# A change to a kernel

A Trainium2 kernel in raw Bass. Each change is traced through the code before it is run; then its result is given, and at the end why.

## The kernel

This version passes the check below. Parts that the changes do not touch are left out, as marked.

~~~python
import concourse.bass as bass
from concourse import mybir
from contextlib import ExitStack
def gnn_then_selected_lstm(
    nc: bass.Bass,
    x: bass.AP,
    src_main: bass.AP,
    src_tail: bass.AP,
    dst_main: bass.AP,
    dst_tail: bass.AP,
    ew_main: bass.AP,
    ew_tail: bass.AP,
    scalars: bass.AP,
    w_ih: bass.AP,
    w_hh: bass.AP,
    b_ih: bass.AP,
    b_hh: bass.AP,
    w_sel_state: bass.AP,
    w_sel_x: bass.AP,
    out: bass.AP,
):
    f32, f16, i32, u32 = mybir.dt.float32, mybir.dt.float16, mybir.dt.int32, mybir.dt.uint32
    ALU, ACT, AX = mybir.AluOpType, mybir.ActivationFunctionType, mybir.AxisListType
    P = 128
    N, D = x.shape
    RT = -(-N // P)
    NP = RT * P
    LAST = N - (RT - 1) * P
    KC = D // P
    S = w_sel_x.shape[2]
    G = 4
    SUB = D // P
    EC = src_main.shape[1]
    ET = src_tail.shape[0]
    ECP = -(-(EC + 1) // 2) * 2
    NN = NP * NP
    CW = NN // P + 1
    ITERS = 10
    COLS = [(c, min(512, NP - c)) for c in range(0, NP, 512)]
    TB = 250
    SG = S * G
    CHUNKS = (N // TB - 1) * SG
    TG = 25
    NBLK = N // TG
    EPS = 1e-5
    WARM = 5
    A, B = 11, 13
    GATE_SCALE = float(2 ** (A + B + 1))
    WB = 4
    WIT = S * KC * 2 // WB
    adj = [nc.dram_tensor(f"adjacency_{b}", (P * CW,), f32, kind="Internal").ap() for b in range(2)]
    gx_dram = nc.dram_tensor("gate_inputs", (SG, P, N, SUB), f32, kind="Internal").ap()
    lx_dram = nc.dram_tensor("logit_inputs", (NP, S), f32, kind="Internal").ap()
    pick_dram = nc.dram_tensor("guessed_sets", (NP,), i32, kind="Internal").ap()
    x1_dram = nc.dram_tensor("x1_rows", (NP, D), f32, kind="Internal").ap()
    ctx = ExitStack()
    with ctx:
        def sb(name, shape, dt, where=ctx):
            return where.enter_context(nc.sbuf_tensor(name, shape, dt))
        def sem(name):
            return ctx.enter_context(nc.semaphore(name))
        ident = sb("ident", [P, P], f32)
        ones = sb("ones", [P, P], f32)
        xT = sb("xT", [P, KC, NP], f32)
        scal = sb("scal", [1, 3 + S], f32)
        scal_b = sb("scal_b", [P, 3 + S], f32)
        ab = sb("ab", [P, 4], f32)
        stats = sb("stats", [P, RT, 6], f32)
        mv = sb("mv", [P, RT, 2], f32)
# ... lines 70 to 83 left out
        with ExitStack() as graph:
            X = sb("X", [P, RT, D], f32, graph)
            O0 = sb("O0", [P, RT, D], f32, graph)
            O1 = sb("O1", [P, RT, D], f32, graph)
            Adj = sb("Adj", [P, RT, NP], f32, graph)
            Adj1 = sb("Adj1", [P, CW], f32, graph)
            sim = sb("sim", [P, 2, NP], f32, graph)
            not_ident = sb("not_ident", [P, P], f32, graph)
            below = sb("below", [P, P], f32, graph)
            src_i = sb("src_i", [P, ECP], i32, graph)
            dst_i = sb("dst_i", [P, ECP], i32, graph)
            src_f = sb("src_f", [P, ECP], f32, graph)
            dst_f = sb("dst_f", [P, ECP], f32, graph)
            ew = sb("ew", [P, ECP], f32, graph)
            key = sb("key", [P, ECP], f32, graph)
            to_dump = sb("to_dump", [P, ECP], f32, graph)
            dump_i = sb("dump_i", [P, 1], i32, graph)
            dump_f = sb("dump_f", [P, 1], f32, graph)
            kdiag = sb("kdiag", [P, 2, P], f32, graph)
            same = sb("same", [P, 2, P], f32, graph)
            junk = sb("junk", [P, 2, P], f32, graph)
            earlier = sb("earlier", [P, 2], f32, graph)
            shift = sb("shift", [P, 2], f32, graph)
            total = sb("total", [P, 2, 1], f32, graph)
            where_ = sb("where_", [P, 2, 1], u32, graph)
            sumsq = sb("sumsq", [P, RT], f32, graph)
            den = sb("den", [P, RT], f32, graph)
            adn = sb("adn", [P, RT], f32, graph)
            bdn = sb("bdn", [P, RT], f32, graph)
        XB = Adj1[:, 0:RT * D].rearrange("p (t d) -> p t d", t=RT)
        WH = sb("WH", [P, S * KC, 2, 4, D], f16)
        with ExitStack() as project:
            wst = sb("wst", [P, WB, 2, D], f32, project)
            wih = sb("wih", [P, G, KC, D], f32, project)
            gstage = sb("gstage", [P, 2, TB, SUB], f32, project)
        gateT = sb("gateT", [P, G * SUB, 33], f32)
        gates = sb("gates", [P, G * SUB], f32)
        acts = sb("acts", [P, G * SUB + SUB], f32)
        cprod = sb("cprod", [P, 2 * SUB], f32)
        osig = sb("osig", [P, SUB], f32)
        tanc = sb("tanc", [P, SUB], f32)
        hfull = sb("hfull", [P, SUB], f32)
        hparts = sb("hparts", [P, SUB, 17], f16)
        lprod = sb("lprod", [P, S, 2 * SUB + 1], f32)
        lpart = sb("lpart", [P, S], f32)
        lmax = sb("lmax", [1, 1], f32)
        lmark = sb("lmark", [1, S], f32)
        pick = sb("pick", [1, 1], i32)
# ... lines 132 to 134 left out
        gx_next = sb("gx_next", [P, 2, TB, SUB], f32)
        lx_row = sb("lx_row", [1, NP, S], f32)
        pick_row = sb("pick_row", [1, NP], i32)
        x1_t = wih_next[:, 0:2, :, :].rearrange("p b k n -> p b (k n)")
        out_t = wih_next[:, 2:4, :, :].rearrange("p b k n -> p b (k n)")
        ps = ctx.enter_context(nc.psum_tensor("ps", [P, 8, 512], f32))
        gate_ps = ps[:, 0, :]
        logit_ps = ps[0:1, 1, 0:S]
        seal_ps = ps[0:1, 2, 0:1]
        unit_ps = ps[:, 3, 0:TB]
        x_in = sem("x_in")
        square_ready = sem("square_ready")
# ... lines 147 to 162 left out
        kd_ready = [sem(f"kd_ready{b}") for b in range(2)]
        kr_ready = [sem(f"kr_ready{b}") for b in range(2)]
        same_ready = [sem(f"same_ready{b}") for b in range(2)]
        earlier_ready = [sem(f"earlier_ready{b}") for b in range(2)]
        shift_ready = [sem(f"shift_ready{b}") for b in range(2)]
        total_mm = [sem(f"total_mm{b}") for b in range(2)]
        edge_out = [sem(f"edge_out{b}") for b in range(2)]
        places_ready = [sem(f"places_ready{b}") for b in range(2)]
        prop_ready = sem("prop_ready")
        scattered = [sem(f"scattered{b}") for b in range(2)]
        adj_in = sem("adj_in")
        adj_sum = sem("adj_sum")
        sim_mm = sem("sim_mm")
        sim_masked = sem("sim_masked")
        sim_exp = sem("sim_exp")
        adj_ready = sem("adj_ready")
        deg_mm = sem("deg_mm")
        prop_mm = sem("prop_mm")
        o_part = sem("o_part")
        o_ready = sem("o_ready")
        x1_ready = sem("x1_ready")
        x1_out = sem("x1_out")
        y_ready = sem("y_ready")
        lx_mm = sem("lx_mm")
        lx_ready = sem("lx_ready")
        lx_out = sem("lx_out")
        graph_free = sem("graph_free")
        wih_in = [sem(f"wih_in{g}") for g in range(G)]
        proj_mm = sem("proj_mm")
        proj_out = sem("proj_out")
        gx_stored = sem("gx_stored")
        whh_in = [sem(f"whh_in{b}") for b in range(WB)]
        whh_scaled = [sem(f"whh_scaled{b}") for b in range(WB)]
        whh_high = [sem(f"whh_high{b}") for b in range(WB)]
        whh_low = [sem(f"whh_low{b}") for b in range(WB)]
        wih_next_in = sem("wih_next_in")
        unit_mm = sem("unit_mm")
        unit_out = sem("unit_out")
# ... lines 201 to 230 left out
        EIT = ECP // 2
        NCH = len(COLS)
        TQ = [(q, min(4, RT - q)) for q in range(0, RT, 4)]
        NTQ = KC * len(TQ)
        block = ctx.enter_context(nc.Block())
        @block.sync
        def _(sp):
# ... lines 238 to 241 left out
            for b in range(2):
                sp.dma_start(adj[b].rearrange("(p n) -> p n", p=P), Adj1[:, :]).then_inc(adj_zeroed, 16)
            for b in range(2):
                sp.wait_ge(scattered[b], 16 * EIT)
            sp.dma_start(Adj[:, :, :], adj[0][0:NN].rearrange("(t p n) -> p t n", p=P, n=NP)).then_inc(adj_in, 16)
            sp.dma_start(Adj1[:, 0:RT * NP].rearrange("p (t n) -> p t n", t=RT),
                         adj[1][0:NN].rearrange("(t p n) -> p t n", p=P, n=NP)).then_inc(adj_in, 16)
            sp.wait_ge(x1_ready, 1)
            sp.dma_start(x1_dram.rearrange("(t p) d -> p t d", p=P), X[:, :, :]).then_inc(x1_out, 16)
# ... lines 251 to 257 left out
            def store(s, g):
                taken = sp.snap(s * (G * SUB) + (g * SUB + SUB + 8))
                landed = sp.snap(s * (16 * G) + (16 * g + 32))
                chunk = sp.snap(s * G + g)
                sp.wait_ge(proj_out, taken)
                sp.sem_inc(stage_seen, 1)
                sp.wait_ge(gx_stored, landed)
                sp.dma_start(gx_dram[bass.ds(chunk, 1), :, 0:TB, :].rearrange("a p t c -> p (a t c)"),
                             gstage[:, g % 2, :, :].rearrange("p t c -> p (t c)")).then_inc(gx_stored, 16)
# ... lines 267 to 284 left out
            def load_unit(c, u):
                sp.dma_start(wih_next[:, bass.ds(u, 1), :, :].rearrange("p a k n -> p (a k) n"),
                             w_units[:, bass.ds(c % SG, 1), :, bass.ds(u, 1), :].rearrange("p a k u n -> p (a k) (u n)")
                             ).then_inc(wih_next_in, 16)
            def store_chunk(c):
                sp.wait_ge(unit_out, sp.snap(c * SUB + (SUB + 1)))
                sp.wait_ge(gx_stored, sp.snap(c * 16 + 16 * (SG + 2)))
                sp.dma_start(gx_dram[bass.ds(c % SG, 1), :, bass.ds((c // SG) * TB + TB, TB), :].rearrange("a p t c -> p (a t c)"),
                             gx_next[:, bass.ds(c % 2, 1), :, :].rearrange("p a t c -> p (a t c)")).then_inc(gx_stored, 16)
# ... lines 294 to 315 left out
        def _(pool):
            pool.wait_ge(consts, 1)
            pool.affine_select(out=below[:, :], in_=ones[:, :], compare_op=ALU.is_gt, fill=0.0, base=0,
                               pattern=[[-1, P]], channel_multiplier=1).then_inc(masks, 1)
            pool.affine_select(out=not_ident[:, :], in_=ones[:, :], compare_op=ALU.not_equal, fill=0.0, base=0,
                               pattern=[[-1, P]], channel_multiplier=1).then_inc(masks, 1)
            pool.wait_ge(consts, 2)
            pool.affine_select(out=ident[:, :], in_=ident[:, :], compare_op=ALU.not_equal, fill=1.0, base=0,
                               pattern=[[-1, P]], channel_multiplier=1).then_inc(masks, 1)
            pool.iota(dump_i[:, :], pattern=[[0, 1]], base=NN, channel_multiplier=1).then_inc(masks, 1)
            last_word = pool.alloc_register("last_word")
            pool.reg_mov(last_word, P * CW - 1)
            pool.wait_ge(adj_zeroed, 32)
            for b in range(2):
                pool.sem_inc(places_free[b], 1)
            with pool.Fori(0, EIT) as i:
                n = pool.snap(i + 1)
                n16 = pool.snap(i * 16 + 16)
                for b in range(2):
                    pool.wait_ge(places_ready[b], n)
                    pool.wait_ge(edge_out[b], n)
                    pool.sem_inc(scatter_seen, 1)
                    pool.indirect_dma_start(
                        out=adj[b].rearrange("(n a) -> n a", a=1),
                        out_offset=bass.IndirectOffsetOnAxis(ap=where_[:, b, :], axis=0),
                        in_=total[:, b, :], in_offset=None, compute_op=ALU.add,
                        bounds_check=last_word, oob_is_err=True).then_inc(scattered[b], 16)
                for b in range(2):
                    pool.wait_ge(scattered[b], n16)
                    pool.sem_inc(places_free[b], 1)
            for b in range(WB):
                pool.sem_inc(whh_low[b], 1)
            with pool.Fori(0, WIT) as i:
                n = pool.snap(i + 1)
                for b in range(WB):
                    j = 2 * (b % 2)
                    chunk = bass.ds(i * (WB // 2) + b // 2, 1)
                    pool.wait_ge(whh_high[b], n)
                    pool.tensor_tensor(WH[:, chunk, 1, j:j + 2, :].rearrange("p a j n -> p (a j n)"),
                                       wst[:, b, :, :].rearrange("p j n -> p (j n)"),
                                       WH[:, chunk, 0, j:j + 2, :].rearrange("p a j n -> p (a j n)"),
                                       ALU.subtract).then_inc(whh_low[b], 1)
            pool.wait_ge(rows_in, 32)
            pool.wait_ge(lx_ready, 2)
            pool.tensor_copy(lprod[0:1, :, 2 * SUB], lx_row[0:1, 0, :]).then_inc(lx0_set, 1)
            def side_steps(t, n, n2):
                pool.wait_ge(lpart_ready, n)
                pool.tensor_copy(lprod[0:1, :, 2 * SUB:2 * SUB + 1].rearrange("a s c -> a (s c)"),
                                 lx_row[0:1, bass.ds(t + 1, 1), :].rearrange("a t s -> a (t s)")).then_inc(lx_next, 1)
                pool.wait_ge(h_full, n2)
                pool.tensor_copy(hist[:, :, bass.ds(t, 1)].rearrange("p s t -> p (s t)"), hfull[:, :]).then_inc(hist_free, 1)
            with pool.Fori(0, N) as t:
                side_steps(t, pool.snap(t + 1), pool.snap(t * 2 + 2))
        @block.scalar
        def _(act):
            chain = [0]
            def link(ins):
                chain[0] += 1
                ins.then_inc(a, 1)
                act.wait_ge(a, chain[0])
# ... lines 376 to 384 left out
            act.wait_ge(scal_mm, 2)
            act.activation(ab[:, 0:2], scal_b[:, 0:2], ACT.Exp).then_inc(ab_ready, 1)
            act.activation(ab[:, 2:3], scal_b[:, 2:3], ACT.Exp, scale=-2.0).then_inc(ab_ready, 1)
            def take_root(n):
                act.wait_ge(square_ready, n)
                act.activation(root[:, :], square[:, :], ACT.Sqrt).then_inc(root_ready, 1)
            take_root(1)
            take_root(2)
            def evacuate_transposes(first):
                for k in range(KC):
                    for q, (r0, m) in enumerate(TQ):
                        i = first + k * len(TQ) + q
                        act.wait_ge(trans_mm, i + 1)
                        act.activation(xT[:, k, r0 * P:(r0 + m) * P], ps[:, i % 8, 0:m * P], ACT.Copy).then_inc(trans_out, 1)
            evacuate_transposes(0)
            act.wait_ge(ab_ready, 3)
            for r in range(RT):
                for c, (c0, m) in enumerate(COLS):
                    act.wait_ge(sim_mm, NCH * r + c + 1)
                    if c0 <= r * P < c0 + m:
                        act.wait_ge(sim_masked, r + 1)
                    if r >= 2:
                        act.wait_ge(adj_ready, r - 1)
                    act.activation(sim[:, r % 2, c0:c0 + m], ps[:, 2 + 3 * (r % 2) + c, 0:m], ACT.Exp,
                                   scale=ab[:, 3:4]).then_inc(sim_exp, 1)
            take_root(3)
            evacuate_transposes(NTQ)
            act.wait_ge(x1_out, 16)
            act.wait_ge(graph_free, 1)
            w_v = w_hh.rearrange("p (c b n) -> p c b n", c=S * KC, b=2)
            def load_half(i, b):
                act.wait_ge(whh_low[b], act.snap(i + 1))
                act.dma_start(wst[:, b, :, :].rearrange("p j n -> p (j n)"),
                              w_v[:, bass.ds(i * (WB // 2) + b // 2, 1), b % 2, :].rearrange("p a n -> p (a n)")).then_inc(whh_in[b], 16)
            def split_halves(i, more):
                for b in range(WB):
                    j = 2 * (b % 2)
                    if b + 2 < WB:
                        load_half(i, b + 2)
                    elif more:
                        load_half(act.snap(i + 1), b + 2 - WB)
                    act.wait_ge(whh_in[b], act.snap(i * 16 + 16))
                    act.activation(wst[:, b, :, 0:3 * P], wst[:, b, :, 0:3 * P], ACT.Copy, scale=float(2 ** (A - 1))).then_inc(whh_scaled[b], 1)
                    act.activation(wst[:, b, :, 3 * P:D], wst[:, b, :, 3 * P:D], ACT.Copy, scale=float(2 ** A)).then_inc(whh_scaled[b], 1)
                    act.wait_ge(whh_scaled[b], act.snap(i * 2 + 2))
                    act.activation(WH[:, bass.ds(i * (WB // 2) + b // 2, 1), 0, j:j + 2, :].rearrange("p a j n -> p (a j n)"),
                                   wst[:, b, :, :].rearrange("p j n -> p (j n)"), ACT.Copy).then_inc(whh_high[b], 1)
            for b in range(2):
                load_half(act.snap(0), b)
            with act.Fori(0, WIT - 1) as i:
                split_halves(i, True)
            split_halves(act.snap(WIT - 1), False)
            act.activation(root[:, :], square[:, :], ACT.Tanh)
            def act_block(i, b, stored):
                act.wait_ge(gblk_in[b], act.snap(i * 16 + 16))
                with act.Fori(0, TG) as tl:
                    n = act.snap(i * (2 * TG) + tl + (b * TG + 1))
                    act.wait_ge(pick_ready, n)
                    act.sem_inc(pick_seen, 1)
                    r = act.value_load(pick[0:1, 0:1], min_val=1, max_val=S)
                    act.activation(gateT[:, :, 32:33].rearrange("p (g c) a -> p g (c a)", g=G),
                                   gblk[:, b, bass.ds(r * G - G, G), bass.ds(tl, 1), :].rearrange("p s t c -> p s (t c)"),
                                   ACT.Copy).then_inc(gx_set, 1)
                    act.wait_ge(gates_ready, n)
                    act.activation(acts[:, 0:G * SUB], gates[:, :], ACT.Tanh, scale=1.0 / GATE_SCALE).then_inc(acts_ready, 1)
# ... lines 450 to 473 left out
        def _(dve):
            chain = [0]
            def link(ins):
                chain[0] += 1
                ins.then_inc(v, 1)
                dve.wait_ge(v, chain[0])
            dve.memset(X[:, RT - 1, :], 0.0).then_inc(zero_set, 1)
            dve.memset(Adj1[:, :], 0.0).then_inc(zero_set, 1)
            dve.memset(ones[:, :], 1.0).then_inc(consts, 1)
            dve.memset(ident[:, :], 0.0).then_inc(consts, 1)
            dve.memset(src_i[:, :], 0)
            dve.memset(dst_i[:, :], 0)
# ... lines 486 to 488 left out
            dve.wait_ge(scal_mm, 1)
            dve.tensor_copy(scal_b[:, :], ps[:, 7, 0:3 + S]).then_inc(scal_mm, 1)
            dve.wait_ge(ab_ready, 2)
            dve.tensor_scalar(ab[:, 3:4], ab[:, 2:3], 0.25, None, ALU.mult).then_inc(ab_ready, 1)
            roots = [0]
            def inverse_root(to):
                roots[0] += 1
                dve.sem_inc(square_ready, 1)
                dve.wait_ge(root_ready, roots[0])
                link(dve.reciprocal(to[:, :], root[:, :]))
                link(dve.tensor_tensor(newton[:, :], to[:, :], to[:, :], ALU.mult))
                link(dve.tensor_tensor(newton[:, :], newton[:, :], square[:, :], ALU.mult))
                link(dve.tensor_scalar(newton[:, :], newton[:, :], -0.5, 1.5, ALU.mult, ALU.add))
                link(dve.tensor_tensor(to[:, :], to[:, :], newton[:, :], ALU.mult))
            def layernorm_stats():
                for r in range(RT):
                    dve.bn_stats(stats[:, r, :], X[:, r, :]).then_inc(v, 1)
                    chain[0] += 1
                dve.wait_ge(v, chain[0])
                for r in range(RT):
                    dve.bn_aggr(mv[:, r, :], stats[:, r, :]).then_inc(v, 1)
                    chain[0] += 1
                dve.wait_ge(v, chain[0])
                link(dve.tensor_scalar(square[:, :], mv[:, :, 1], EPS, None, ALU.add))
                inverse_root(rstd)
# ... lines 514 to 521 left out
            for r in range(RT):
                dve.tensor_scalar(O1[:, r, :], O0[:, r, :], sumsq[:, r:r + 1], None, ALU.mult).then_inc(xn_ready, 1)
            dve.wait_ge(masks, 4)
            link(dve.tensor_copy(dump_f[:, :], dump_i[:, :]))
# ... lines 526 to 535 left out
            with dve.Fori(0, EIT) as i:
# ... lines 537 to 539 left out
                for b in range(2):
                    dve.tensor_scalar(kdiag[:, b, :], ident[:, :], kcol[b], None, ALU.mult).then_inc(kd_ready[b], 1)
                for b in range(2):
                    dve.wait_ge(kr_ready[b], n)
                    dve.tensor_scalar(same[:, b, :], ps[:, 2 * b, 0:P], kcol[b], None, ALU.is_equal).then_inc(same_ready[b], 1)
                    dve.scalar_tensor_tensor(out=junk[:, b, :], in0=ps[:, 2 * b, 0:P], scalar=kcol[b], in1=below[:, :],
                                             op0=ALU.is_equal, op1=ALU.mult, accum_out=earlier[:, b:b + 1]).then_inc(earlier_ready[b], 1)
                for b in range(2):
                    dve.wait_ge(earlier_ready[b], n)
                    dve.scalar_tensor_tensor(out=shift[:, b:b + 1], in0=earlier[:, b:b + 1], scalar=1.0, in1=dcol[b],
                                             op0=ALU.min, op1=ALU.mult).then_inc(shift_ready[b], 1)
                for b in range(2):
                    dve.wait_ge(shift_ready[b], n)
                    dve.wait_ge(places_free[b], n)
                    dve.tensor_tensor(where_[:, b, :], shift[:, b:b + 1], kcol[b], ALU.add).then_inc(places_ready[b], 1)
                    dve.wait_ge(total_mm[b], n)
                    dve.tensor_copy(total[:, b, :], ps[:, 2 * b + 1, 0:1]).then_inc(edge_out[b], 1)
            dve.wait_ge(adj_in, 32)
            for r in range(RT):
                dve.tensor_tensor(Adj[:, r, :], Adj[:, r, :], Adj1[:, r * NP:(r + 1) * NP], ALU.add).then_inc(adj_sum, 1)
            for r in range(RT):
                c = r // 4
                q = r * P - COLS[c][0]
                dve.wait_ge(sim_mm, NCH * r + c + 1)
                blk = ps[:, 2 + 3 * (r % 2) + c, q:q + P]
                dve.tensor_tensor(blk, blk, not_ident[:, :], ALU.mult).then_inc(sim_masked, 1)
                dve.wait_ge(adj_sum, r + 1)
                dve.wait_ge(sim_exp, NCH * (r + 1))
                dve.tensor_tensor(Adj[:, r, :], Adj[:, r, :], sim[:, r % 2, :], ALU.mult).then_inc(adj_ready, 1)
            dve.wait_ge(deg_mm, 1)
            link(dve.tensor_scalar(den[:, :], ps[:, 0, 0:RT], ab[:, 0:1], ab[:, 1:2], ALU.mult, ALU.add))
            link(dve.tensor_scalar(den[:, :], den[:, :], ab[:, 0:1], None, ALU.add))
            link(dve.reciprocal(den[:, :], den[:, :]))
            link(dve.tensor_scalar(adn[:, :], den[:, :], ab[:, 0:1], None, ALU.mult))
            link(dve.tensor_scalar(bdn[:, :], den[:, :], ab[:, 1:2], None, ALU.mult))
            for r in range(RT):
                link(dve.tensor_scalar(XB[:, r, :], O0[:, r, :], bdn[:, r:r + 1], None, ALU.mult))
            dve.sem_inc(prop_ready, 1)
            with dve.Fori(0, ITERS // 2) as i:
                for half, (old, new) in enumerate(((O0, O1), (O1, O0))):
                    for r in range(RT):
                        dve.scalar_tensor_tensor(out=new[:, r, :], in0=old[:, r, :], scalar=adn[:, r:r + 1], in1=XB[:, r, :],
                                                 op0=ALU.mult, op1=ALU.add).then_inc(o_part, 1)
                    for r in range(RT):
                        n = dve.snap(i * (2 * RT) + (half * RT + r + 1))
                        dve.wait_ge(o_part, n)
                        dve.wait_ge(prop_mm, n)
                        dve.scalar_tensor_tensor(out=new[:, r, :], in0=ps[:, r % 8, :], scalar=adn[:, r:r + 1], in1=new[:, r, :],
                                                 op0=ALU.mult, op1=ALU.add).then_inc(o_ready, 1)
                    dve.wait_ge(o_ready, n)
            dve.wait_ge(o_ready, ITERS * RT)
            for r in range(RT):
                link(dve.tensor_tensor(X[:, r, :], X[:, r, :], O0[:, r, :], ALU.add))
            dve.sem_inc(x1_ready, 1)
            layernorm_stats()
            for r in range(RT):
                dve.tensor_scalar(O1[:, r, :], X[:, r, :], mv[:, r, 0:1], rstd[:, r:r + 1], ALU.subtract, ALU.mult).then_inc(y_ready, 1)
            dve.wait_ge(small_in, 16 * 5)
            dve.wait_ge(lx_mm, 1)
            bsel = scal_b[:, 3:3 + S].rearrange("p (a s) -> p a s", a=1).broadcast_to([P, RT, S])
            link(dve.tensor_tensor(lx_t[:, :, :], ps[:, 0, 0:RT * S].rearrange("p (t s) -> p t s", s=S), bsel, ALU.add))
            link(dve.memset(lx_t[0:1, 0, :], 0.0))
            link(dve.memset(lx_t[0:1, 0, 0:1], 1.0))
            link(dve.tensor_reduce(lx_m[:, :], lx_t[:, :, :], AX.X, ALU.max))
            link(dve.tensor_tensor(lx_w[:, :, :], lx_t[:, :, :], lx_m[:, :].rearrange("p (t a) -> p t a", a=1).broadcast_to([P, RT, S]), ALU.is_ge))
            link(dve.tensor_tensor(lx_w[:, :, :], lx_w[:, :, :], ramp[:, :].rearrange("p (a s) -> p a s", a=1).broadcast_to([P, RT, S]), ALU.mult))
            dve.tensor_reduce(pick_t[:, :], lx_w[:, :, :], AX.X, ALU.max).then_inc(lx_ready, 1)
            link(dve.tensor_tensor(biases[:, :], biases[:, :], bias2[:, :], ALU.add))
            bv = biases[:, :].rearrange("p (s g c) -> p s g c", s=S, g=G)
            link(dve.tensor_scalar(bv[:, :, 0:3, :], bv[:, :, 0:3, :], GATE_SCALE / 2, None, ALU.mult))
            link(dve.tensor_scalar(bv[:, :, 3:4, :], bv[:, :, 3:4, :], GATE_SCALE, None, ALU.mult))
            link(dve.tensor_scalar(wsel[:, :, 0:SUB], wsel[:, :, 0:SUB], 0.5, None, ALU.mult))
            link(dve.tensor_scalar(wsel[:, :, SUB:2 * SUB], wsel[:, :, SUB:2 * SUB], float(2.0 ** -(B + 1)), None, ALU.mult))
            gv = gscale[:, :].rearrange("p (s g c) -> p s g c", s=S, g=G)
            link(dve.memset(gv[:, :, 0:3, :], GATE_SCALE / 2))
# ... lines 615 to 618 left out
            dve.sem_inc(gx_stored, 32)
            with dve.Fori(0, S) as s:
                for c in range(G * SUB):
                    if c % SUB == 0:
                        dve.wait_ge(gx_stored, dve.snap(s * (16 * G) + 16 * (c // SUB + 1)))
                    dve.wait_ge(proj_mm, dve.snap(s * (G * SUB) + (c + 1)))
                    dve.tensor_scalar(gstage[:, c // SUB % 2, :, c % SUB], ps[:, c % 8, 0:TB], GATE_SCALE if c // SUB == 3 else GATE_SCALE / 2,
                                      biases[:, bass.ds(s * (G * SUB) + c, 1)], ALU.mult, ALU.add).then_inc(proj_out, 1)
            for b in range(WB):
                dve.wait_ge(whh_low[b], WIT + 1)
# ... lines 629 to 638 left out
            dve.wait_ge(lx0_set, 1)
            dve.tensor_reduce(lpart[:, :], lprod[:, :, :], AX.X, ALU.add).then_inc(lpart_ready, 1)
            def choose(n):
                dve.wait_ge(logits_mm, n)
                dve.tensor_reduce(lmax[:, :], logit_ps, AX.X, ALU.max).then_inc(lmax_ready, 1)
                dve.wait_ge(lmax_ready, n)
                dve.scalar_tensor_tensor(out=lmark[:, :], in0=logit_ps, scalar=lmax[:, 0:1], in1=ramp[0:1, :],
                                         op0=ALU.is_ge, op1=ALU.mult).then_inc(lmark_ready, 1)
                dve.wait_ge(lmark_ready, n)
                dve.tensor_reduce(pick[:, :], lmark[:, :], AX.X, ALU.max).then_inc(pick_ready, 1)
            def cell(n, n2):
# ... lines 650 to 652 left out
                dve.wait_ge(gx_set, n)
                dve.tensor_reduce(gates[:, :], gateT[:, :, 0:33:16], AX.X, ALU.add).then_inc(gates_ready, 1)
                dve.wait_ge(acts_ready, n)
                dve.scalar_tensor_tensor(out=cprod[:, :], in0=acts[:, 0:2 * SUB], scalar=1.0, in1=acts[:, 3 * SUB:5 * SUB],
                                         op0=ALU.add, op1=ALU.mult).then_inc(cprod_ready, 1)
                dve.tensor_scalar(osig[:, :], acts[:, 2 * SUB:3 * SUB], 1.0, float(2 ** B), ALU.add, ALU.mult).then_inc(osig_ready, 1)
                dve.wait_ge(cprod_ready, n)
                dve.scalar_tensor_tensor(out=acts[:, 4 * SUB:5 * SUB], in0=cprod[:, SUB:2 * SUB], scalar=0.5, in1=cprod[:, 0:SUB],
                                         op0=ALU.mult, op1=ALU.add).then_inc(c_ready, 1)
                dve.wait_ge(osig_ready, n)
                dve.wait_ge(lx_next, n)
# ... lines 664 to 670 left out
                dve.wait_ge(h_full, n2)
                dve.tensor_tensor(hparts[:, :, 16], hfull[:, :], hparts[:, :, 0], ALU.subtract).then_inc(h_ready, 1)
            def logit_parts(n):
                dve.wait_ge(lprod_c, n)
                dve.tensor_tensor(lprod[:, :, SUB:2 * SUB], hfull[:, :].rearrange("p (a c) -> p a c", a=1).broadcast_to([P, S, SUB]),
                                  wsel[:, :, SUB:2 * SUB], ALU.mult).then_inc(lprod_h, 1)
                dve.wait_ge(lprod_h, n)
                dve.tensor_reduce(lpart[:, :], lprod[:, :, :], AX.X, ALU.add).then_inc(lpart_ready, 1)
            choose(1)
            dve.sem_inc(unit_out, 1)
            def step(t):
                n = dve.snap(t + 1)
                cell(n, dve.snap(t * 2 + 2))
                logit_parts(n)
                choose(dve.snap(t + 2))
                return n
            with dve.Fori(0, CHUNKS) as c:
                with dve.Fori(0, SUB) as u:
# ... lines 689 to 692 left out
                    dve.tensor_scalar(gx_next[:, bass.ds(c % 2, 1), :, bass.ds(u, 1)].rearrange("p a t c -> p (a t c)"), unit_ps,
                                      gscale[:, bass.ds(column, 1)], biases[:, bass.ds(column, 1)],
                                      ALU.mult, ALU.add).then_inc(unit_out, 1)
            with dve.Fori(CHUNKS * SUB, N - 1) as t:
                step(t)
            cell(N, 2 * N)
            for t in range(RT):
# ... lines 700 to 707 left out
                for s in range(SUB):
                    dve.scalar_tensor_tensor(out=out_v[:, s, :, :],
                                             in0=ps[0:rows, 2 + b, s * P:(s + 1) * P].rearrange("p (j q) -> p j q", j=4),
                                             scalar=float(2.0 ** -(B + 1)), in1=x1_v[:, s, :, :],
                                             op0=ALU.mult, op1=ALU.add).then_inc(out_sum, 1)
        @block.tensor
        def _(pe):
            pe.wait_ge(consts, 1)
            pe.wait_ge(small_in, 16 * 5)
            nc.tensor.matmul(ps[:, 7, 0:3 + S], ones[0:1, :], scal[0:1, :], start=True, stop=True).then_inc(scal_mm, 1)
            pe.wait_ge(masks, 4)
            pe.wait_ge(scal_mm, 2)
            def transposes(src, first, ready, want):
                for k in range(KC):
                    for q, (r0, m) in enumerate(TQ):
                        i = first + k * len(TQ) + q
                        if i >= 8:
                            pe.wait_ge(trans_out, i - 7)
                        for r in range(r0, r0 + m):
                            if k == 0:
                                pe.wait_ge(ready, r + 1)
                            last = nc.tensor.transpose(ps[:, i % 8, (r - r0) * P:(r - r0 + 1) * P],
                                                       src[:, r, k * P:(k + 1) * P], ident[:, :])
                        last.then_inc(trans_mm, 1)
            transposes(O1, 0, xn_ready, 0)
            pe.wait_ge(trans_out, NTQ)
            with pe.Fori(0, EIT) as i:
                n = pe.snap(i + 1)
                for b in range(2):
                    pe.wait_ge(kd_ready[b], n)
                    nc.tensor.matmul(ps[:, 2 * b, 0:P], ones[:, :], kdiag[:, b, :], start=True, stop=True).then_inc(kr_ready[b], 1)
                for b in range(2):
                    pe.wait_ge(same_ready[b], n)
                    nc.tensor.matmul(ps[:, 2 * b + 1, 0:1], same[:, b, :], ew[:, bass.ds(i * 2 + b, 1)],
                                     start=True, stop=True).then_inc(total_mm[b], 1)
            pe.wait_ge(edge_out[0], EIT)
            pe.wait_ge(edge_out[1], EIT)
            for r in range(RT):
                for c, (c0, m) in enumerate(COLS):
                    if r >= 2:
                        pe.wait_ge(sim_exp, NCH * (r - 2) + c + 1)
                    for k in range(KC):
                        last = nc.tensor.matmul(ps[:, 2 + 3 * (r % 2) + c, 0:m], xT[:, k, r * P:(r + 1) * P],
                                                xT[:, k, c0:c0 + m], start=(k == 0), stop=(k == KC - 1))
                    last.then_inc(sim_mm, 1)
            pe.wait_ge(adj_ready, RT)
            for r in range(RT):
                for c in range(RT):
                    last = nc.tensor.matmul(ps[:, 0, r:r + 1], Adj[:, c, r * P:(r + 1) * P], ones[:, 0:1],
                                            start=(c == 0), stop=(c == RT - 1))
            last.then_inc(deg_mm, 1)
            pe.wait_ge(prop_ready, 1)
            with pe.Fori(0, ITERS // 2) as i:
                for half, old in enumerate((O0, O1)):
                    if half == 1:
                        pe.wait_ge(o_ready, pe.snap(i * (2 * RT) + RT))
                    for r in range(RT):
                        if r >= 8:
                            pe.wait_ge(o_ready, pe.snap(i * (2 * RT) + (half * RT + r - 7)))
                        for c in range(RT):
                            last = nc.tensor.matmul(ps[:, r % 8, :], Adj[:, c, r * P:(r + 1) * P], old[:, c, :],
                                                    start=(c == 0), stop=(c == RT - 1))
                        last.then_inc(prop_mm, 1)
                pe.wait_ge(o_ready, pe.snap(i * (2 * RT) + 2 * RT))
            transposes(O1, NTQ, y_ready, 0)
            pe.wait_ge(trans_out, 2 * NTQ)
            pe.sem_inc(graph_free, 1)
            for t in range(RT):
                for k in range(KC):
                    last = nc.tensor.matmul(ps[:, 0, t * S:(t + 1) * S], xT[:, k, t * P:(t + 1) * P], wselx[:, k, :],
                                            start=(k == 0), stop=(k == KC - 1))
            last.then_inc(lx_mm, 1)
            pe.wait_ge(lx_ready, 1)
            with pe.Fori(0, S) as s:
                n16 = pe.snap(s * 16 + 16)
                for g in range(G):
                    pe.wait_ge(wih_in[g], n16)
                    for u in range(SUB):
                        c = g * SUB + u
                        pe.wait_ge(proj_out, pe.snap(s * (G * SUB) + (c + 1)))
                        for k in range(KC):
                            last = nc.tensor.matmul(ps[:, c % 8, 0:TB], wih[:, g, k, u * P:(u + 1) * P],
                                                    xT[:, k, 0:TB], start=(k == 0), stop=(k == KC - 1))
                        last.then_inc(proj_mm, 1)
            for b in range(WB):
                pe.wait_ge(whh_low[b], WIT + 1)
            def products(s, n, first):
                if first:
                    pe.wait_ge(h_ready, n)
                for k in range(KC):
                    for part in range(2):
                        if first and k == 1 and part == 0:
                            pe.wait_ge(lpart_ready, n)
                            nc.tensor.matmul(logit_ps, ones[:, 0:1], lpart[:, :], start=True, stop=True).then_inc(logits_mm, 1)
                        for j in range(4):
                            nc.tensor.matmul(gate_ps[32 * j:32 * j + 17, :], hparts[:, k, :], WH[:, s * KC + k, part, j, :],
                                             start=(k == 0 and part == 0), stop=(k == KC - 1 and part == 1),
                                             tile_position=(0, 32 * j))
            def products_of(chosen, n, first):
                with pe.If_lt(chosen, 3):
                    with pe.If_lt(chosen, 2):
                        products(3, n, first)
                    with pe.Else():
                        products(2, n, first)
                with pe.Else():
                    with pe.If_lt(chosen, 4):
                        products(1, n, first)
                    with pe.Else():
                        products(0, n, first)
# ... lines 817 to 821 left out
            def step(t, n):
                pe.reg_load(guess, pick_row[0:1, bass.ds(t, 1)])
                products_of(guess, n, True)
                pe.wait_ge(pick_ready, n)
                pe.sem_inc(pick_seen, 1)
                pe.reg_load(chosen, pick[0:1, 0:1])
                with pe.If_ne(chosen, guess):
                    products_of(chosen, n, False)
                nc.tensor.matmul(seal_ps, hparts[:, 0, 0:1], hparts[:, 0, 0:1], start=True, stop=True).then_inc(gates_mm, 1)
            def unit(c, u, n, w_in):
                pe.wait_ge(wih_next_in, w_in)
                pe.wait_ge(unit_out, n)
                for k in range(KC):
                    last = nc.tensor.matmul(unit_ps, wih_next[:, u, k, :], xT[:, k, bass.ds((c // SG) * TB + TB, TB)],
                                            start=(k == 0), stop=(k == KC - 1))
                last.then_inc(unit_mm, 1)
            with pe.Fori(0, CHUNKS) as c:
                with pe.Fori(0, SUB) as u:
# ... lines 840 to 859 left out
            for t in range(RT):
# ... lines 861 to 863 left out
                for s in range(SUB):
                    last = nc.tensor.transpose(ps[0:rows, 2 + t % 2, s * P:(s + 1) * P], hist[:, s, t * P:t * P + rows], ident[:, :])
                last.then_inc(out_mm, 1)
def kernel(**inputs):
    import numpy as np
# ... lines 869 to 872 left out
    P, D, S = 128, get["x"].shape[1], get["L0_ffn_W_ih"].shape[0]
# ... lines 874 to 876 left out
    def cut(a):
        return a[:main].reshape(P, main // P), a[main:].reshape(edges - main, 1)
    def by_unit(a):
        a = a.reshape(S, 4, 4, 4, 32)[::-1, order]
        return a.transpose(2, 4, 0, 1, 3).reshape(P, S * 16)
# ... lines 882 to 904 left out
    for name, a in arrays.items():
        a = np.ascontiguousarray(a)
        given[f"in_{name}"] = a
        args.append(nc.dram_tensor(f"in_{name}", a.shape, mb.dt.from_np(a.dtype), kind="ExternalInput").ap())
    out = nc.dram_tensor("out_rows", get["x"].shape, mb.dt.from_np(get["x"].dtype), kind="ExternalOutput").ap()
# ... lines 910 to 913 left out
~~~

## The check

Each version is built for the chip and then run in the instruction-level simulator with its race detector on. The run must end, and the outputs must be finite and agree with the reference within bounds. A version can fail by a data race, a semaphore race, a deadlock, NaN or inf, wrong values, a read of memory that it has not written, or a refusal by the build. The simulator fills memory that was never written with NaN and refuses most reads of bytes that still belong to an earlier tile.

## Change 1, to the kernel above

~~~diff
--- before.py
+++ after.py
@@ -45,6 +45,7 @@
     EPS = 1e-5
     WARM = 5
     A, B = 11, 13
+    MS, OS = 15, 11
     GATE_SCALE = float(2 ** (A + B + 1))
     WB = 4
     WIT = S * KC * 2 // WB
@@ -110,7 +111,12 @@
             den = sb("den", [P, RT], f32, graph)
             adn = sb("adn", [P, RT], f32, graph)
             bdn = sb("bdn", [P, RT], f32, graph)
-        XB = Adj1[:, 0:RT * D].rearrange("p (t d) -> p t d", t=RT)
+        M_parts = Adj1[:, 0:RT * NP].bitcast(f16).rearrange("p (a t n) -> p a t n", a=2, t=RT)
+        O_parts = [o[:, :, :].bitcast(f16).rearrange("p t (a d) -> p a t d", a=2) for o in (O0, O1)]
+        adj_words = Adj[:, :, :].rearrange("p t n -> p (t n)")
+        XB = adj_words[:, 0:RT * D].rearrange("p (t d) -> p t d", t=RT)
+        T = adj_words[:, RT * D:2 * RT * D].rearrange("p (t d) -> p t d", t=RT)
+        inv_b = sim[:, 0, :]
         WH = sb("WH", [P, S * KC, 2, 4, D], f16)
         with ExitStack() as project:
             wst = sb("wst", [P, WB, 2, D], f32, project)
@@ -178,8 +184,12 @@
         adj_ready = sem("adj_ready")
         deg_mm = sem("deg_mm")
         prop_mm = sem("prop_mm")
-        o_part = sem("o_part")
-        o_ready = sem("o_ready")
+        m_ready = sem("m_ready")
+        m_high = sem("m_high")
+        m_low = sem("m_low")
+        t_ready = sem("t_ready")
+        t_high = sem("t_high")
+        t_low = sem("t_low")
         x1_ready = sem("x1_ready")
         x1_out = sem("x1_out")
         y_ready = sem("y_ready")
@@ -343,6 +353,18 @@
                 for b in range(2):
                     pool.wait_ge(scattered[b], n16)
                     pool.sem_inc(places_free[b], 1)
+            for r in range(RT):
+                pool.wait_ge(m_high, r + 1)
+                pool.tensor_tensor(M_parts[:, 1, r, :], Adj[:, r, :], M_parts[:, 0, r, :], ALU.subtract).then_inc(m_low, 1)
+            def low_part(new, r, n):
+                pool.wait_ge(t_high, n)
+                pool.tensor_tensor(new[:, 1, r, :], T[:, r, :], new[:, 0, r, :], ALU.subtract).then_inc(t_low, 1)
+            for r in range(RT):
+                low_part(O_parts[1], r, r + 1)
+            with pool.Fori(0, ITERS // 2) as i:
+                for half in range(2):
+                    for r in range(RT):
+                        low_part(O_parts[half], r, pool.snap(i * (2 * RT) + (RT + half * RT + r + 1)))
             for b in range(WB):
                 pool.sem_inc(whh_low[b], 1)
             with pool.Fori(0, WIT) as i:
@@ -407,6 +429,18 @@
                         act.wait_ge(adj_ready, r - 1)
                     act.activation(sim[:, r % 2, c0:c0 + m], ps[:, 2 + 3 * (r % 2) + c, 0:m], ACT.Exp,
                                    scale=ab[:, 3:4]).then_inc(sim_exp, 1)
+            for r in range(RT):
+                act.wait_ge(m_ready, r + 1)
+                act.activation(M_parts[:, 0, r, :], Adj[:, r, :], ACT.Copy).then_inc(m_high, 1)
+            def high_part(new, r, n):
+                act.wait_ge(t_ready, n)
+                act.activation(new[:, 0, r, :], T[:, r, :], ACT.Copy).then_inc(t_high, 1)
+            for r in range(RT):
+                high_part(O_parts[1], r, r + 1)
+            with act.Fori(0, ITERS // 2) as i:
+                for half in range(2):
+                    for r in range(RT):
+                        high_part(O_parts[half], r, act.snap(i * (2 * RT) + (RT + half * RT + r + 1)))
             take_root(3)
             evacuate_transposes(NTQ)
             act.wait_ge(x1_out, 16)
@@ -567,31 +601,40 @@
                 dve.wait_ge(sim_exp, NCH * (r + 1))
                 dve.tensor_tensor(Adj[:, r, :], Adj[:, r, :], sim[:, r % 2, :], ALU.mult).then_inc(adj_ready, 1)
             dve.wait_ge(deg_mm, 1)
-            link(dve.tensor_scalar(den[:, :], ps[:, 0, 0:RT], ab[:, 0:1], ab[:, 1:2], ALU.mult, ALU.add))
-            link(dve.tensor_scalar(den[:, :], den[:, :], ab[:, 0:1], None, ALU.add))
-            link(dve.reciprocal(den[:, :], den[:, :]))
-            link(dve.tensor_scalar(adn[:, :], den[:, :], ab[:, 0:1], None, ALU.mult))
-            link(dve.tensor_scalar(bdn[:, :], den[:, :], ab[:, 1:2], None, ALU.mult))
+            for c, (c0, m) in enumerate(COLS):
+                link(dve.tensor_scalar(inv_b[:, c0:c0 + m], ps[:, c, 0:m], ab[:, 0:1], ab[:, 1:2], ALU.mult, ALU.add))
+            link(dve.tensor_scalar(inv_b, inv_b, ab[:, 0:1], None, ALU.add))
+            link(dve.reciprocal(inv_b, inv_b))
+            for r in range(RT):
+                link(dve.scalar_tensor_tensor(out=junk[:, 0, :], in0=inv_b[:, r * P:(r + 1) * P], scalar=1.0, in1=ident[:, :],
+                                              op0=ALU.mult, op1=ALU.mult, accum_out=den[:, r:r + 1]))
+            link(dve.tensor_scalar(adn[:, :], den[:, :], ab[:, 0:1], float(2 ** MS), ALU.mult, ALU.mult))
+            link(dve.tensor_scalar(bdn[:, :], den[:, :], ab[:, 1:2], float(2 ** OS), ALU.mult, ALU.mult))
+            link(dve.tensor_scalar(inv_b, inv_b, ab[:, 0:1], float(2 ** MS), ALU.mult, ALU.mult))
+            for r in range(RT):
+                link(dve.tensor_tensor(Adj[:, r, :], Adj[:, r, :], inv_b, ALU.mult))
+                blk = Adj[:, r, r * P:(r + 1) * P]
+                dve.scalar_tensor_tensor(out=blk, in0=ident[:, :], scalar=adn[:, r:r + 1], in1=blk,
+                                         op0=ALU.mult, op1=ALU.add).then_inc(m_ready, 1)
+            dve.wait_ge(m_low, RT)
+            for r in range(RT):
+                dve.tensor_scalar(T[:, r, :], O0[:, r, :], float(2 ** OS), None, ALU.mult).then_inc(t_ready, 1)
             for r in range(RT):
                 link(dve.tensor_scalar(XB[:, r, :], O0[:, r, :], bdn[:, r:r + 1], None, ALU.mult))
             dve.sem_inc(prop_ready, 1)
             with dve.Fori(0, ITERS // 2) as i:
-                for half, (old, new) in enumerate(((O0, O1), (O1, O0))):
+                for half in range(2):
                     for r in range(RT):
-                        dve.scalar_tensor_tensor(out=new[:, r, :], in0=old[:, r, :], scalar=adn[:, r:r + 1], in1=XB[:, r, :],
-                                                 op0=ALU.mult, op1=ALU.add).then_inc(o_part, 1)
-                    for r in range(RT):
-                        n = dve.snap(i * (2 * RT) + (half * RT + r + 1))
-                        dve.wait_ge(o_part, n)
-                        dve.wait_ge(prop_mm, n)
-                        dve.scalar_tensor_tensor(out=new[:, r, :], in0=ps[:, r % 8, :], scalar=adn[:, r:r + 1], in1=new[:, r, :],
-                                                 op0=ALU.mult, op1=ALU.add).then_inc(o_ready, 1)
-                    dve.wait_ge(o_ready, n)
-            dve.wait_ge(o_ready, ITERS * RT)
-            for r in range(RT):
-                link(dve.tensor_tensor(X[:, r, :], X[:, r, :], O0[:, r, :], ALU.add))
+                        dve.wait_ge(prop_mm, dve.snap(i * (2 * RT) + (half * RT + r + 1)))
+                        dve.scalar_tensor_tensor(out=T[:, r, :], in0=ps[:, r % 8, :], scalar=float(2.0 ** -MS), in1=XB[:, r, :],
+                                                 op0=ALU.mult, op1=ALU.add).then_inc(t_ready, 1)
+            dve.wait_ge(t_ready, (ITERS + 1) * RT)
+            for r in range(RT):
+                link(dve.scalar_tensor_tensor(out=X[:, r, :], in0=T[:, r, :], scalar=float(2.0 ** -OS), in1=X[:, r, :],
+                                              op0=ALU.mult, op1=ALU.add))
             dve.sem_inc(x1_ready, 1)
             layernorm_stats()
+            dve.wait_ge(t_low, (ITERS + 1) * RT)
             for r in range(RT):
                 dve.tensor_scalar(O1[:, r, :], X[:, r, :], mv[:, r, 0:1], rstd[:, r:r + 1], ALU.subtract, ALU.mult).then_inc(y_ready, 1)
             dve.wait_ge(small_in, 16 * 5)
@@ -751,24 +794,23 @@
                                                 xT[:, k, c0:c0 + m], start=(k == 0), stop=(k == KC - 1))
                     last.then_inc(sim_mm, 1)
             pe.wait_ge(adj_ready, RT)
-            for r in range(RT):
-                for c in range(RT):
-                    last = nc.tensor.matmul(ps[:, 0, r:r + 1], Adj[:, c, r * P:(r + 1) * P], ones[:, 0:1],
-                                            start=(c == 0), stop=(c == RT - 1))
+            for c, (c0, m) in enumerate(COLS):
+                for r in range(RT):
+                    last = nc.tensor.matmul(ps[:, c, 0:m], ones[:, :], Adj[:, r, c0:c0 + m], start=(r == 0), stop=(r == RT - 1))
             last.then_inc(deg_mm, 1)
             pe.wait_ge(prop_ready, 1)
             with pe.Fori(0, ITERS // 2) as i:
-                for half, old in enumerate((O0, O1)):
-                    if half == 1:
-                        pe.wait_ge(o_ready, pe.snap(i * (2 * RT) + RT))
+                for half in range(2):
+                    old = O_parts[1 - half]
                     for r in range(RT):
-                        if r >= 8:
-                            pe.wait_ge(o_ready, pe.snap(i * (2 * RT) + (half * RT + r - 7)))
+                        pe.wait_ge(t_ready, pe.snap(i * (2 * RT) + (half * RT + r + RT - 7)))
                         for c in range(RT):
-                            last = nc.tensor.matmul(ps[:, r % 8, :], Adj[:, c, r * P:(r + 1) * P], old[:, c, :],
-                                                    start=(c == 0), stop=(c == RT - 1))
+                            if r == 0:
+                                pe.wait_ge(t_low, pe.snap(i * (2 * RT) + (half * RT + c + 1)))
+                            for m_part, o_part in ((0, 0), (0, 1), (1, 0)):
+                                last = nc.tensor.matmul(ps[:, r % 8, :], M_parts[:, m_part, c, r * P:(r + 1) * P], old[:, o_part, c, :],
+                                                        start=(c == 0 and m_part + o_part == 0), stop=(c == RT - 1 and m_part == 1))
                         last.then_inc(prop_mm, 1)
-                pe.wait_ge(o_ready, pe.snap(i * (2 * RT) + 2 * RT))
             transposes(O1, NTQ, y_ready, 0)
             pe.wait_ge(trans_out, 2 * NTQ)
             pe.sem_inc(graph_free, 1)
~~~

### Trace

1. The diff, hunk by hunk.
 - Constants MS=15 and OS=11 are added.
 - Views: `M_parts` is f16 over Adj1, `O_parts` is f16 over O0 and O1, `XB` moves into Adj, `T` is the next RT*D words of Adj, and `inv_b` is sim slot 0.
 - Semaphores: o_part and o_ready go. m_ready, m_high, m_low, t_ready, t_high and t_low come.
 - Pool gets low parts of M and T. Scalar gets high parts.
 - Vector gets the column inverse in `inv_b`, the scaled M, the initial T, a shorter loop, an X update from T and a wait on t_low.
 - Tensor gets the degree as a broadcast in banks c, and three f16 products per block over banks r % 8.

2. Sizes. N is not printed. D = 512, since `gates` [P, G*SUB] meets `reshape(S, 4, 4, 4, 32)`, so SUB = KC = 4; the arms `products(3)` to `products(0)` give S = 4. N is a multiple of TB = 250. `T` needs 2*RT*512 <= RT*NP, so NP >= 1024. For N = 1250, the late buffers WH (131072 bytes), xT (20480), lx_row (20480), gx_next (8000) and pick_row (5120) take 185152. Left-out buffers follow: `gblk` with 2*16*25*4 words is 12800, `wih_next` is at least 8192, and `hist` with 4*N words is 20000. The sum is 226144, over the limit of about 208 KiB. N = 1000 therefore fits best: RT = 8, NP = 1024, NCH = 2. XB and T then fill words 0..4095 and 4096..8191 of Adj exactly.

3. View bounds. Adj1 has CW = 8193 words. The slice takes 8192, or 16384 halves, as 2*8*1024. O0 rows of 512 words become 2*512 halves per tile, so high and low of row r stay inside row r. No allocation is added, so space is unchanged. Six names replace two semaphores. The printed lists come to 68, against the 256 on the core, of which some are reserved.

4. Degree. `ones` transposed times Adj gives the column sum of Adj on every partition, in banks 0 and 1. Who last used bank 1? The edge loop's total, drained by `edge_out`, on which Tensor waits for EIT. The similarity used banks 2, 3, 5 and 6. A 512-column fp32 output fills one bank, which is legal. deg_mm follows the last matmul, and matmuls complete in order.

5. `inv_b` overwrites sim slot 0. Its last reader is the Vector multiply of r = 6. Tensor waits `adj_ready` >= 8 before deg_mm, and Vector waits deg_mm, so that read is done. Scalar's exps ended before `adj_ready`. Each inv_b step is under `link`, which supplies the wait that the Trainium skill's VectorE page demands for a same-engine read after write.

6. Diagonal extraction. inv*1.0*ident with `accum_out` leaves inv at node r*128+p, whether the accumulator adds or takes a maximum over nonnegatives. den is linked. adn = den*a*2^15 and bdn = den*b*2^11. Then inv_b becomes inv*a*2^15. The order is right: the extractions come before this last scaling. Pointer and immediate scalars are mixed, and immediates are fp32. One PSUM tensor at most is read per instruction.

7. M. Row r of Adj is multiplied under a link, then blk gains ident*adn and m_ready rises. Scalar writes high row r over Adj1. Is Adj1 still needed? Its sum reads finished through `adj_sum`, which Vector awaited before `adj_ready`. Pool waits m_high r+1 and writes low. Pool mixes f32 and f16 in the same form as its `WH` subtract, on SBUF only. m_low = 8 implies both readers of every Adj row are finished, and `dve.wait_ge(m_low, RT)` comes before T or XB touches Adj. Closed.

8. Algebra. The old form was adn*(AdjᵀO) + adn*O + bdn*O0. The product M_parts[c, r block]ᵀ*old[c] carries the column scaling on the output node, plus adn on the diagonal. The scales give 2^15*2^11, and `2.0 ** -MS` leaves 2^11, matching XB. X takes T*2^-11. Correct.

9. fp16 range. A column of M sums to (a*deg + a)/(a*deg + a + b) <= 1 for nonnegative weights, so entries are at most 32768. O0's making is left out; if it is the layer norm over 512, its size is at most about 22.6, and times 2048 that is 46300, below 65504. The iterations average, so they do not grow. Padding nodes have X = 0 and denominator a+b, hence finite. The dropped low*low term is about 2^-22. The three products keep near-fp32 accuracy.

10. Start flags. c = 0 with parts (0,0) starts; c = 7 with (1,0) stops. Each bank holds one group at a time. No interleaving closes that.

11. First trip, g = 0. Vector writes T rows 0..7, t_ready reaches 8, and XB reads O0 under links before `prop_ready`. Scalar and Pool fill O1 high and low. O1's earlier reads by Tensor transposes ended before the first evacuation finished on Scalar. Tensor waits t_ready >= r+1 and t_low >= c+1 for c = 0..7 during r = 0. T[0] is overwritten only after prop_mm 1, which implies t_low 8, so old T is fully read. Scalar writes O0 at t_ready 9, after prop_ready and thus after XB. Closed.

12. Middle trip, i = 2, half = 1, g = 5. The bank r wait is 32+8+r+1 = 41+r. The previous reader of bank r is row r of trip 4, whose t_ready is 8+4*8+r+1 = 41+r. Equal. Would this hold with RT = 10? Bank 0 would last be used by row 8 and the wait would fall short; step 2 makes that size improbable. Old is O_parts[0], filled by the last half. t_low waits 41..48 match Pool's count 8+32+r+1. New parts go to O_parts[1], last read in trip 4; prop_mm of trip 5 comes after those matmuls.

13. Last trip, g = 9. t_ready ends at 88, t_high and t_low too: 8 + 5*16 = 88. `dve.wait_ge(t_ready, 88)` orders the T reads. X links finish before x1_ready.

14. O1 is rewritten for y by Vector. Scalar and Pool write generation 10 there. `dve.wait_ge(t_low, (ITERS + 1) * RT)` covers both, since t_low follows t_high. Tensor's last O1 read was trip 8.

15. The removed wait at the end of Tensor's loop: the next writes are the transposes into bank 0, with NTQ = 8 and i = 8. `trans_out` >= 1 is already true, but k = 0 waits y_ready 1, which is after Vector's t_ready 88. All banks are drained. Reuse of graph memory sits behind graph_free, hence behind y_ready and t_low.

16. Cycles. Vector waits m_low, and Pool and Scalar need only m_ready. Scalar reaches the M copies after its exps; `take_root(3)` comes after the loop, matching Vector's third inverse_root. Pool reaches them after the scatters. Each trip runs Tensor, Vector, Scalar, Pool, Tensor without a wait for a later count. Each new semaphore has one incrementing engine. Tensor takes 32 snaps per loop body; the printed projection loops already take about 20. Whether registers run short is not shown by any printed line.

17. No fault follows from the printed lines at RT = 8. The riskiest access is the reuse of bank r % 8 without the old end-of-half wait, closed by `pe.wait_ge(t_ready, ... + r + RT - 7)`. The T overlay of Adj is next, closed by m_low. What remains is the unprinted size, the unprinted O0 and the register count. The forecast is a pass.

Verdict before the run: it passes the check (chance of passing: 85 in 100).

### Result

The version failed with a data race.

~~~text
PsumBankConflict: PSUM bank conflict (core 0): PE WRITE(ps) and the earlier DVE READ(ps) both use PSUM bank 0, partitions 0-31, and nothing orders them: the earlier instruction is DVE instruction #1188 and engine PE is only synchronized with DVE instructions through #1182.
Prior Instruction I-1735 : DVE TensorScalarPtr wait:S[prop_mm]>=R[DVE_tmp_1732] out=[dt.float32@Adj_set+9216:[[12800, 128], [1, 512]]] in=[dt.float32@ps_set:[[4096, 128], [1, 512]], 0.000030517578125, dt.float32@Adj_set+4096:[[12800, 128], [1, 512]]] op0=AluOpType.mult reverse0=False op1=AluOpType.add reverse1=False apply_transpose=False is_tensor_scalar_addr=False is_scalar_tensor_tensor=True is_tensor_tensor_scan=False negate_second_output=False  update:S[t_ready]++1
Current Instruction I-2904 :  PE Matmult wait:S[t_low]>=R[PE_tmp_2834] out=[dt.float32@ps_set:[[4096, 128], [1, 512]]] in=[dt.float16@O0_set:[[10240, 128], [1, 512]], dt.float16@Adj1_set:[[25602, 128], [1, 128]]] start_tensor_calc=True stop_tensor_calc=False tile_size=(128, 128) tile_position=(0, 0) 
~~~

## Trying a fix

Step 12 named it: strides 12800 and 10240 give RT = 10, and the Vector output at 9216 is T row 8 reading bank 0. For r = 0 Tensor's `t_ready` wait counts only through row 2, six short, matching #1188 against #1182. Rows 0 and 1 need 9 and 10.

~~~diff
--- before.py
+++ after.py
@@ -804,5 +804,6 @@
                     old = O_parts[1 - half]
                     for r in range(RT):
-                        pe.wait_ge(t_ready, pe.snap(i * (2 * RT) + (half * RT + r + RT - 7)))
+                        drained = r + RT - 7 if r >= 8 else max(range(r, RT, 8)) + 1
+                        pe.wait_ge(t_ready, pe.snap(i * (2 * RT) + (half * RT + drained)))
                         for c in range(RT):
                             if r == 0:
~~~

Each wait now counts the last Vector read of its bank: rows 8 and 9 for banks 0 and 1, row r for banks 2 to 7, and this half's rows 0 and 1 for r = 8 and 9. Every counted read depends only on earlier products, so no cycle arises, and trip 0 is met by the initial 10. The number of snaps is unchanged. Numerical bounds and races in later code, which the stopped run never reached, remain the risk. Chance of passing: 88 in 100.

The patched version passed the check.

The patched version passed, so the new counts remove the reported conflict; that they add no order beyond what each bank needs follows from the code, not from the pass. It was not run on a chip. Row 1's new count was not tested alone, and is already implied by row 0's `t_low` waits. "trip 0 is met by the initial 10" is false for rows 8 and 9: they ask for 11 and 12, from that trip's rows 0 and 1. The split products and the overlap are kept.

## Why change 1 failed

The rule is that a bank's next writer waits for its last reader, across the end of a half too. Before the change, `pe.wait_ge(o_ready, pe.snap(i * (2 * RT) + RT))` and the wait at the body's end gave that order.

The Trainium skill's PSUM page says that hardware does not arbitrate such an overlap: it raises an error and corrupts reads. Row 9's matmuls lie between, so an overlap on a chip is possible but not shown.

The trace in hindsight. Step 12 asked the right question, "Would this hold with RT = 10?", answered that the wait falls short, then dismissed it through step 2. Step 2 took RT = 8 from a space sum that gave left-out buffers their own space under assumed shapes, and that exclusion was unsound.

Printed code pointed past 8: the removed `if r >= 8:` guard is dead at RT = 8, and `ps[:, 2 + 3 * (r % 2) + c, 0:m]` leaves room for three banks, as NCH = 3 needs. The wait fails for any RT above 8 that is not a multiple of 8. Step 15 took the wait at the end of Tensor's loop body as guarding only the transposes after the loop; inside the loop the next writes are row 0's matmuls of the following trip, into bank 0. Step 17 then named the faulty wait as what closes the risk.

At RT = 10 other numbers change: CW is 12801, the degree fills banks 0 to 2, sim slot 0 is last read at r = 8, `m_low` ends at 10, the final `t_ready` is 110, and NTQ is 12. None brings a second fault: bank 2's similarity readers finish before `adj_ready` is complete, the transposes still wait on `y_ready`, and the patched version passed.

To carry over. When a whole-phase wait is replaced by per-row counts over banks `r % 8`, work out the previous reader of each bank across the phase boundary for a row count that is not a multiple of 8. Do not exclude that row count by a space sum over unprinted buffers.
